# A change to a kernel

A Trainium2 kernel in raw Bass. Each change is traced through the code before it is run; then its result is given, and at the end why.

## The inputs

From the reference program:

~~~python
kernel_name = 'mk_macaron_d1_jaxref_r4_9d5a06'
~~~

The reference program's inputs, by name, type and shape:

~~~text
L0_attn_x: float32 [4, 1024, 256]
L0_attn_lnq_s: float32 [256]
L0_attn_lnq_b: float32 [256]
L0_attn_Wq: float32 [256, 1024]
L0_attn_bq: float32 [1024]
L0_attn_lnk_s: float32 [256]
L0_attn_lnk_b: float32 [256]
L0_attn_Wk: float32 [256, 1024]
L0_attn_bk: float32 [1024]
L0_attn_lnv_s: float32 [256]
L0_attn_lnv_b: float32 [256]
L0_attn_Wv: float32 [256, 1024]
L0_attn_bv: float32 [1024]
L0_attn_Wo: float32 [1024, 256]
L0_attn_bo: float32 [256]
L0_attn_lnm_s: float32 [256]
L0_attn_lnm_b: float32 [256]
L0_attn_W1: float32 [256, 512]
L0_attn_b1: float32 [512]
L0_attn_W2: float32 [512, 256]
L0_attn_b2: float32 [256]
L0_ffn_gate_W: float32 [256, 8]
L0_ffn_W1: float32 [8, 256, 128]
L0_ffn_b1: float32 [8, 128]
L0_ffn_W2: float32 [8, 128, 256]
L0_ffn_b2: float32 [8, 256]
L0_ffn_Ws1: float32 [256, 128]
L0_ffn_bs1: float32 [128]
L0_ffn_Ws2: float32 [128, 256]
L0_ffn_bs2: float32 [256]
L0_ffn_route_scale: float32 []
~~~

## The kernel

This version passes the check below. Parts that the changes do not touch are left out, as marked.

~~~python
from contextlib import ExitStack
import numpy as np
import concourse.bass as bass
from concourse import mybir
F32 = mybir.dt.float32
F32R = mybir.dt.float32r
U32 = mybir.dt.uint32
ALU = mybir.AluOpType
ACT = mybir.ActivationFunctionType
AX = mybir.AxisListType
P = 128
B, S, D = 4, 1024, 256
TOK = B * S
H, HD = 16, 64
AHD = H * HD
E, HID = 8, 128
NE = E + 1
MH = 2 * D
DC = D // P
BT = 512
NT = BT // P
NB = TOK // BT
# ... lines 23 to 42 left out
class Rooms:
    def __init__(self):
        self.small = Room(0, 3)
        self.loads = Room(3, 22)
        self.xin = Room(25, 8)
        self.second = Room(33, 24)
        self.first = Room(57, 48)
        self.wide = Room(105, 64)
        self.rows = Room(169, 16)
        self.tail = Room(185, 20)
        self.kept = Room(205, 2)
# ... lines 54 to 56 left out
        self.kept = {}
# ... lines 58 to 62 left out
    def sb(self, name, shape, dt=F32, room=None):
        if room is not None:
            return self.nc.alloc_sbuf_tensor_at(f"{self.tag}_{name}", shape, dt, offset=room.take(shape))
        return self.ctx.enter_context(self.nc.sbuf_tensor(f"{self.tag}_{name}", shape, dt))
    def ps(self, name, shape, bank=None):
# ... lines 68 to 74 left out
        return self.ctx.enter_context(self.nc.semaphore(f"{self.tag}_{name}"))
# ... lines 76 to 81 stand in the diff
        WHOLE.append(Whole(nc))
    whole = WHOLE[-1]
    kept = whole.kept
    rooms = Rooms()
    m = Bank(nc, whole.ctx, tag)
    if tail:
        ident = m.sb("ident", [P, P], room=rooms.kept)
        b2s = m.sb("b2s", [P, D], F32R, room=rooms.kept)
        mhalf = m.sb("mhalf", [P, NT], room=rooms.kept)
        b1 = m.sb("b1", [P, NE], room=rooms.small)
# ... lines 92 to 99 left out
        kept.update(ident=ident, b2s=b2s, mhalf=mhalf, b1=b1, gwp=gwp, rsc=rsc, iota=iota, ebase=ebase, bias=bias,
                    w1=w1_kept, w2=w2_kept, sel=sel_kept, small=rooms.small.at, last=rooms.kept.at)
        sel_in = m.sb("sel_in", [P, E * P], room=rooms.loads)
        w1_in = m.sb("w1_in", [P, DC * NE * HID], room=rooms.loads)
        w2_in = m.sb("w2_in", [P, NE * D], room=rooms.loads)
        xin = m.sb("xin", [P, 2, NT, D], room=rooms.xin)
        w2p = m.sb("w2p", [P, 2, NE * D], F32R, room=rooms.second)
        gated = m.sb("gated", [P, 3, BT], room=rooms.second)
        w1p = m.sb("w1p", [P, 2, DC * NE * HID], F32R, room=rooms.first)
        xT = m.sb("xT", [P, 2, DC, 2, BT], F32R, room=rooms.first)
        sel = m.sb("sel", [P, E * P], F32R, room=rooms.first)
        xn = m.sb("xn", [P, NT, D], room=rooms.first)
        gpad = m.sb("gpad", [P, NT, P], room=rooms.first)
        gst = m.sb("gst", [P, 2, BT], F32R, room=rooms.first)
# ... lines 114 to 120 stand in the diff
        zT = m.sb("zT", [P, DC, 2, BT], F32R, room=rooms.tail)
        qkv_s = m.sb("qkv_s", [P, DC, 2, AHD], F32R, room=rooms.wide)
# ... lines 123 to 130 left out
        HID_BANK, GBC_BANK, ACC_BANK, AUX_BANK = 0, 2, 4, 6
    else:
        rooms.small.at = kept["small"]
        rooms.tail.skip(4)
        rooms.first.skip(16)
        ident, b2s, mhalf, b1, gwp = (kept[x] for x in ("ident", "b2s", "mhalf", "b1", "gwp"))
        rsc, iota, ebase = (kept[x] for x in ("rsc", "iota", "ebase"))
        w1p = m.sb("w1p", [P, 2, DC * NE * HID], F32R, room=rooms.loads)
# ... lines 139 to 144 stand in the diff
        xT = m.sb("xT", [P, 2, DC, 2, BT], F32R, room=rooms.rows)
        xn = m.sb("xn", [P, NT, D], room=rooms.second)
        gst = m.sb("gst", [P, 2, BT], F32R, room=rooms.second)
        hp = m.sb("hp", [P, 3, 2, BT], F32R, room=rooms.first)
# ... lines 149 to 154 stand in the diff
    gl = m.sb("gl", [P, NT, E], room=rooms.small)
# ... lines 156 to 162 left out
    ga = m.sb("ga", [P, NT, E], room=rooms.small)
    gb_ = m.sb("gb_", [P, NT, E], room=rooms.small)
    ghi = m.sb("ghi", [P, NT, E], F32R, room=rooms.small)
    hid = m.ps("hid", [P, 2, BT], HID_BANK)
    gbc = m.ps("gbc", [P, 2, BT], GBC_BANK)
# ... lines 168 to 176 stand in the diff
    s = {n: m.sem(n) for n in names.split()}
# ... lines 178 to 180 left out
    def shared(e):
        return e == 0
    def weights_of(e):
        return (e - 1) % NE
# ... lines 185 to 197 stand in the diff
    def on_sync(sp):
        def first_loads():
            sp.dma_start(xin[:, 0], rows_of(src, 0)).then_inc(s["x_in"], 16)
            for to, from_ in ((ident, w["ident"]), (gw_in, w["gw"]), (iota, w["iota"]),
                              (rsc, w["rscale"].partition_broadcast(P))):
# ... lines 203 to 209 stand in the diff
            sp.dma_start(w2_in[:], w["w2"]).then_inc(s["w2_in"], 16)
            sp.dma_start(ln[:], w["ln_qkv"]).then_inc(s["qkv_in"], 16)
            sp.dma_start(c_in[:], w["c_qkv"]).then_inc(s["qkv_in"], 16)
# ... lines 213 to 225 stand in the diff
            sp.dma_start(w1p[:].bitcast(F32), kept["w1"]).then_inc(s["w1_back"], 16)
            sp.dma_start(sel[:].bitcast(F32), kept["sel"]).then_inc(s["w1_back"], 16)
        def second_back():
            sp.dma_start(w2p[:].bitcast(F32), kept["w2"]).then_inc(s["w2_back"], 16)
            sp.wait_ge(s["xn"], 1)
# ... lines 231 to 238 stand in the diff
            sp.wait_ge(s["zT_lo"], (i + 2) * DC)
# ... lines 240 to 242 left out
        def store_rows(i, to):
            sp.wait_ge(s["res"], i * 2 + 2)
            sp.dma_start(to, res[:]).then_inc(s["res_out"], 16)
# ... lines 246 to 252 stand in the diff
                again = rows_of(src, fixed(i))
            if has(i, -1):
                to = rows_of(dst, fixed(i - 1))
                if tail:
                    z_to = rows_of(tail["z"], fixed(i - 1))
            if tail and has(i, -2):
                store_zT(i - 2, zT_rows(fixed(i - 2)))
            if has(i, -1):
                sp.wait_ge(s["res"], i * 2)
            if has(i):
                sp.dma_start(xres[:], again).then_inc(s["xres"], 16)
            if has(i, -1):
                store_rows(i - 1, to)
            if has(i, 2):
                sp.wait_ge(s["xn"], i + 2)
# ... lines 268 to 273 stand in the diff
        if tail:
# ... lines 275 to 296 left out
        return dict(store_zT_ahead=lambda: store_zT(NB - 2, zT_rows(NB - 2)),
                    store_rows=lambda: store_rows(NB - 1, rows_of(dst, NB - 1)),
                    store_z=lambda: store_z(NB - 1, rows_of(tail["z"], NB - 1)),
                    store_zT=lambda: store_zT(NB - 1, zT_rows(NB - 1)))
    def on_scalar(act):
# ... lines 302 to 312 left out
        def qkv_hi(k, c):
# ... lines 314 to 320 left out
            act.activation(qkv_s[:, c, 0], qkv_in[:, k, c], ACT.Identity, scale=ln[:, k, c, 0:1])\
                .then_inc(s["qkv_hi"], 1)
# ... lines 323 to 332 stand in the diff
                act.wait_ge(s["zT_out"], i * 16 + 16)
            act.activation(zT[:, c, 0], ps, ACT.Identity).then_inc(s["zT_hi"], 1)
        def hi(i, e, first):
# ... lines 336 to 344 left out
        def body(i, par, first, last):
            for e in range(NE):
                act.wait_ge(s["hid"], i * NE + e + 1)
                if e >= 3 or not first:
                    act.wait_ge(s["h_lo"], i * NE + e - 2)
                act.activation(act_out[:, e % 3], hid[:, (par + e) % 2], ACT.Gelu,
                               bias=b1[:, weights_of(e):weights_of(e) + 1]).then_inc(s["gelu"], 1)
                if e > 0:
# ... lines 353 to 360 stand in the diff
                    zn_norm(i - 1)
                if e == 8 and tail and not first:
                    for c in range(DC):
                        zt_hi(i - 1, c, aux[:, c])
                if tail and (first or last):
                    for k, c in QKV_AT.get((first, e), ()):
                        qkv_hi(k, c)
                if tail and last and e in SUMS_AT:
                    bias_product(SUMS_AT[e])
        if tail:
# ... lines 371 to 373 left out
            act.wait_ge(s["gate_in"], 64)
# ... lines 375 to 387 stand in the diff
        else:
            whole.mlp["scalar"](act, dict(xt_hi=lambda: xt_hi(0, 0)))
            act.preload_act_table(ACT.Gelu)
        over_blocks(act, body)
        hi(NB - 1, E, False)
        return dict(z_norm=lambda: z_norm(NB - 1), zn_norm=lambda: zn_norm(NB - 1),
# ... lines 394 to 400 stand in the diff
            pool.memset(gpad[:], 0.0).then_inc(s["padded"], 1)
            pool.wait_ge(s["padded"], 1)
            pool.memset(gpad[:, :, 2 * E:LOW + E + 1:LOW - E], 1.0).then_inc(s["padded"], 1)
            pool.wait_ge(s["padded"], 2)
        def rstds(stats, ready, rstd, veps, powed, n, minus_mean=None):
# ... lines 406 to 412 left out
        def x_rstd(i):
            rstds(mv, s["stats"], rs, s["veps"], s["rstd"], i + 1)
        def z_rstds(i, which):
            n = i * 2 + which + 1
            rstds(zmv, s["z_stats"], zrs, s["z_veps"], s["z_rs"], n, zshift)
            pool.wait_ge(s["z_rs"], n)
            pool.tensor_tensor(zshift[:], zshift[:], zrs[:], ALU.mult).then_inc(s["z_rstd"], 1)
        def expneg(i):
            pool.wait_ge(s["neg"], i + 1)
# ... lines 422 to 439 stand in the diff
        return dict(z_rstds=lambda which: z_rstds(NB - 1, which))
    def on_vector(dve):
        def norm_stats(x, t6, out, bn, stats, nbn):
# ... lines 443 to 447 left out
            for t in range(NT):
# ... lines 449 to 455 stand in the diff
            if not first:
                dve.wait_ge(s["xT_ps"], i * DC)
            for t in range(NT):
# ... lines 459 to 471 stand in the diff
            dve.scalar_tensor_tensor(out=nl[:], in0=ps[:, :, 0], scalar=-1.0, in1=gl[:],
                                     op0=ALU.mult, op1=ALU.add).then_inc(s["neg"], 1)
# ... lines 474 to 494 left out
        def gates(i):
            link = linker(i * GC + 6)
            dve.tensor_tensor(ws[:], top[:, :, 0], top[:, :, 1], ALU.add)
            link(dve.tensor_copy(idf[:], idx[:]))
            link(dve.reciprocal(ws[:], ws[:]))
            for k in range(TOP):
                o = dve.tensor_tensor(wt[:, :, k], top[:, :, k], ws[:], ALU.mult)
            link(o)
            places = iota[:].unsqueeze(1).broadcast_to([P, NT, E])
            dve.tensor_tensor(ga[:], places, idf[:, :, 0:1].broadcast_to([P, NT, E]), ALU.is_equal)
            link(dve.tensor_tensor(gb_[:], places, idf[:, :, 1:2].broadcast_to([P, NT, E]), ALU.is_equal))
            dve.tensor_tensor(ga[:], ga[:], wt[:, :, 0:1].broadcast_to([P, NT, E]), ALU.mult)
            link(dve.tensor_tensor(gb_[:], gb_[:], wt[:, :, 1:2].broadcast_to([P, NT, E]), ALU.mult))
            link(dve.tensor_tensor(ga[:], ga[:], gb_[:], ALU.add))
            dve.tensor_copy(ghi[:], ga[:]).then_inc(s["gate"], 1)
            dve.wait_ge(s["gate"], (i + 1) * GC)
# ... lines 511 to 525 stand in the diff
            dve.tensor_tensor(hp[:, e % 3, 1], from_[:, e % 3], hp[:, e % 3, 0].bitcast(F32),
                              ALU.subtract).then_inc(s["h_lo"], 1)
# ... lines 528 to 546 left out
        def bias_sum(k):
            dve.wait_ge(s["scaled"], k + 1)
# ... lines 549 to 557 stand in the diff
        def qkv_bias(ps, n, which):
# ... lines 559 to 567 left out
        dve.sem_inc(s["res_out"], 16)
        if tail:
            dve.sem_inc(s["zT_lo"], DC)
            x_stats(0, 0)
            x_norm(0, 0, True)
# ... lines 573 to 587 stand in the diff
            def gates_ahead():
                dve.wait_ge(s["padded"], 2)
                choices(0)
                gates(0)
            whole.mlp["vector"](dve, dict(x_stats=lambda: x_stats(0, 0), x_norm=lambda: x_norm(0, 0, True),
                                          xt_lo=lambda: xt_lo(0, 0), neg_logits=lambda: neg_logits(0), gates=gates_ahead))
# ... lines 594 to 632 stand in the diff
                if tail and first and e == 2:
# ... lines 634 to 644 left out
        return dict(z_stats=lambda: z_stats(NB - 1), zz_stats=lambda: zz_stats(NB - 1),
# ... lines 646 to 673 stand in the diff
            if e >= 2 or not first:
                pe.wait_ge(s["gelu"], i * NE + e - 1)
            n = 0
            x = weights_of(e)
            for c in range(DC):
                for a, b in PARTS:
                    o = pe.matmul(hid[:, (par + e) % 2], w1p[:, a, (c * NE + x) * HID:(c * NE + x + 1) * HID],
                                  xT[:, par, c, b], start=(n == 0), stop=(n == 5))
# ... lines 682 to 714 stand in the diff
                for a, b in PARTS:
                    o = pe.matmul(acc[:, t], hp[:, e % 3, a, t * P:(t + 1) * P],
# ... lines 717 to 743 left out
        def body(i, par, first, last):
            for e in range(NE):
# ... lines 746 to 753 left out
                gate(i, e, par, first)
                if e >= 2:
# ... lines 756 to 773 stand in the diff
            keep_warm(20)
            transposes(0, xn, s["xn"], s["xT_ps"])
            keep_warm(22)
# ... lines 777 to 783 stand in the diff
        over_blocks(pe, body)
# ... lines 785 to 792 left out
        return dict(zT_up=zT_up, bias=later_bias)
# ... lines 794 to 814 left out
def attention_phase(nc, turns, tag, w, zT, w_split, bias, att):
    PAIRS = AHD // P
# ... lines 817 to 824 left out
    kept = whole.kept
    f = whole.ffn_sems
    m = Bank(nc, whole.ctx, tag)
    rooms = Rooms()
    rooms.kept.at = kept["last"]
    ident, bsb = kept["ident"], kept["bias"]
# ... lines 831 to 836 left out
    staged = m.sb("staged", [P, 2, BT], room=rooms.xin)
# ... lines 838 to 843 left out
    half = m.sb("half", [P, 2, BT], room=rooms.tail)
    ao = m.sb("ao", [P, 2, 2, BT], room=rooms.tail)
    pj = m.ps("pj", [P, BT], 0)
    ov = m.ps("ov", [P, BT], 1)
    tr = m.ps("tr", [P, 2, BT], 2)
    sc = m.ps("sc", [P, 2, S], 4)
# ... lines 850 to 856 stand in the diff
          STEPS + 9: ("Q", 1), STEPS + 11: ("V", 1), STEPS + 13: ("V", 2), STEPS + 15: ("V", 3)}
# ... lines 858 to 860 left out
    PER = sum(x is not None for x in PLAN)
    AHEAD = len(FIRST) + sum(x is not None for x in PLAN_FIRST) - PER
# ... lines 863 to 868 left out
        ahead = len(FIRST) if isinstance(it, int) and it == 0 else it * PER + AHEAD
# ... lines 870 to 908 left out
    def on_sync(sp, ahead):
        rest = whole.ffn["sync"](sp)
        def fixed(x):
            return x if isinstance(x, int) else sp.snap(x)
# ... lines 913 to 939 left out
        def store(it, slot, pairs):
            b, hp = pair_of(it, slot)
# ... lines 942 to 949 stand in the diff
# ... lines 950 to 1037 left out
        for n, (kind, part) in enumerate(FIRST):
# ... lines 1039 to 1109 left out
            pool.tensor_scalar(hi[0], x0, 1.0, 1.0, ALU.mult, ALU.mult).then_inc(s["head0_hi"], 1)
            pool.tensor_scalar(hi[1], x1, 1.0, 1.0, ALU.mult, ALU.mult).then_inc(s["head1_hi"], 1)
# ... lines 1112 to 1115 left out
            pool.tensor_tensor(lo[1], x1, hi[1].bitcast(F32), ALU.subtract).then_inc(s["split"], 1)
            pool.wait_ge(s["split"], n + 1)
        for n, (kind, part) in enumerate(FIRST):
# ... lines 1119 to 1121 left out
                pool.sem_inc(s["split"], 4)
# ... lines 1123 to 1128 left out
                pool.tensor_scalar(hi[0], x0, 1.0, 1.0, ALU.mult, ALU.mult).then_inc(s["head0_hi"], 1)
# ... lines 1130 to 1143 left out
        def body(it, first, last):
            for k in steps(last):
                if (k > 0 and not last) or (k == 0 and not first):
                    normalise(it * ITER + k - 1, (k - 1) % ITER)
                v = finished_at(k, first)
                if v and v[2] % 4 == 3:
                    pool.wait_ge(s["ov_read"], it * BLOCKS + v[2] + 1)
                    pool.wait_ge(s["half"], it * BLOCKS + v[2] + 1)
                    pool.tensor_tensor(ao[:, v[0]], ao[:, v[0]], half[:], ALU.add).then_inc(s["att"], 1)
                if k > 0 or not first:
                    lows(it, k - 1) if k > 0 else lows(it - 1, ITER - 1)
                if not last and piece_at(it, k):
                    kind, part, n, slot = piece_at(it, k)
                    if kind == "V":
                        values_hi(part, n, slot, alike(it, k, "V"))
                    else:
                        pool.wait_ge(s["normed"], it * ITER + k)
                        heads_hi(kind, part, n, slot, (k // STEPS + 1) % 2, alike(it, k, kind))
                if first and k in (1, 3):
                    rest["z_rstds"](k // 3)
                if ends(it) and k >= STEPS:
                    ahead["weights"](k - STEPS)
        over_iterations(pool, body)
    def on_vector(dve, ahead):
        rest = whole.ffn["vector"](dve)
        for n, (kind, part) in enumerate(FIRST):
            if kind != "V":
# ... lines 1171 to 1178 stand in the diff
                v = finished_at(k, first)
# ... lines 1180 to 1250 left out
        for n, (kind, part) in enumerate(FIRST):
# ... lines 1252 to 1333 left out
    whole.att = dict(sync=on_sync, scalar=on_scalar, gpsimd=on_gpsimd, vector=on_vector, tensor=on_tensor)
    whole.att_sems = s
def mlp_phase(nc, turns, tag, w, att, z, x1, x2):
    PAIRS = AHD // P
    HP = PAIRS // 2
    HC = MH // P
    PARTS = ((0, 0), (0, 1), (1, 0))
    whole = WHOLE[-1]
    kept = whole.kept
    f, a = whole.ffn_sems, whole.att_sems
    m = Bank(nc, whole.ctx, tag)
    rooms = Rooms()
    rooms.kept.at = kept["last"]
    ident, mhalf = kept["ident"], kept["mhalf"]
    ln = m.sb("ln", [P, DC, 2], room=rooms.kept)
    b1_in = m.sb("b1_in", [P, HC], room=rooms.kept)
    b1 = m.sb("b1", [P, HC], room=rooms.kept)
    st6 = m.sb("st6", [P, NT, 6], room=rooms.kept)
    mv = m.sb("mv", [P, NT, 2], room=rooms.kept)
    rs = m.sb("rs", [P, NT], room=rooms.kept)
    shift = m.sb("shift", [P, NT], room=rooms.kept)
    wo_in = m.sb("wo_in", [P, PAIRS, D], room=rooms.loads)
    w1_in = m.sb("w1_in", [P, DC, MH], room=rooms.loads)
    w2_in = m.sb("w2_in", [P, HC, D], room=rooms.loads)
# ... lines 1358 to 1361 left out
    xin = m.sb("xin", [P, 2, NT, D], room=rooms.first)
# ... lines 1363 to 1369 left out
    act_out = m.sb("act_out", [P, HC, BT], room=rooms.wide)
# ... lines 1371 to 1375 left out
    hn = m.sb("hn", [P, NT, D], room=rooms.second)
    w2 = m.sb("w2", [P, 2, HC, D], F32R, room=rooms.second)
    res = m.sb("res", [P, NT, D], room=rooms.tail)
    rooms.tail.skip(8)
    zin = m.sb("zin", [P, 2, NT, D], room=rooms.tail)
    hT_ps = m.ps("hT_ps", [P, DC, BT], 0)
    hid = m.ps("hid", [P, 2, BT], 2)
# ... lines 1383 to 1390 stand in the diff
        with eng.Fori(0, (NB - 4) // 2) as it:
# ... lines 1392 to 1395 left out
    def has(i, ahead=0):
        return not isinstance(i, int) or 0 <= i + ahead < NB
    def on_sync(sp, ahead):
        def fixed(i):
            return i if isinstance(i, int) else sp.snap(i)
        def rows_of(ap, i):
            return ap.rearrange("(n t p) d -> n p t d", t=NT, p=P)[bass.ds(i, 1)].rearrange("n p t d -> p (n t) d")
# ... lines 1403 to 1429 left out
        for half in range(2):
# ... lines 1431 to 1486 left out
        for half in range(2):
            att_hi(1, 1, half)
        def body(i, par):
            if has(i, -1):
                gelu(i - 1, 0)
                for hc in range(1, HC):
                    gelu(i - 1, hc)
                    hid_hi(i - 1, hc - 1)
                hid_hi(i - 1, HC - 1)
            if has(i):
                act.wait_ge(s["rstd"], i + 1)
                if has(i, -1):
                    act.wait_ge(s["hT_ps"], i * DC)
                for t in range(NT):
                    o = act.activation(hn[:, t], h[:, t], ACT.Identity, bias=shift[:, t:t + 1], scale=rs[:, t:t + 1])
                o.then_inc(s["hn"], 1)
            if has(i, 2):
                att_hi(i + 2, par, 0)
            if isinstance(i, int) and i == NB - 1:
                ahead["xt_hi"]()
            if has(i):
                hT_hi(i)
            if has(i, 2):
                att_hi(i + 2, par, 1)
        over_steps(act, body)
    def on_gpsimd(pool, ahead):
# ... lines 1513 to 1522 left out
        def weights(n):
# ... lines 1524 to 1529 left out
                pool.tensor_scalar(wo[:, 0, g], wo_in[:, g], 1.0, 1.0, ALU.mult, ALU.mult).then_inc(s["w_hi"], 1)
# ... lines 1531 to 1538 left out
                pool.tensor_scalar(w2[:, 0], w2_in[:], 1.0, 1.0, ALU.mult, ALU.mult).then_inc(s["w_hi"], 1)
            if n == 6:
                pool.wait_ge(s["w_hi"], 3)
                pool.tensor_tensor(w2[:, 1], w2_in[:], w2[:, 0].bitcast(F32), ALU.subtract).then_inc(s["w_ready"], 1)
            if n == 8:
# ... lines 1544 to 1555 stand in the diff
        whole.att["gpsimd"](pool, dict(weights=weights))
        def body(i, par):
            if isinstance(i, int) and i == NB - 3:
                ahead["pad"]()
            if has(i):
                x_bias(i, par)
                if has(i, -1):
                    pool.wait_ge(s["hn"], i)
                pool.wait_ge(s["stats"], i + 1)
# ... lines 1565 to 1573 stand in the diff
            if has(i, 1):
                z_bias(i + 1, 1 - par)
            if isinstance(i, int) and i == NB - 2:
                ahead["x_rstd"]()
            if isinstance(i, int) and i == NB - 1:
                ahead["expneg"]()
        over_steps(pool, body)
    def on_vector(dve, ahead):
# ... lines 1582 to 1586 left out
        def hid_lo(i, hc):
            dve.wait_ge(s["hid_hi"], i * HC + hc + 1)
            dve.tensor_tensor(hid_s[:, hc, 1], act_out[:, hc], hid_s[:, hc, 0].bitcast(F32),
# ... lines 1590 to 1596 stand in the diff
            att_lo(1, 1, half)
# ... lines 1598 to 1637 left out
                dve.tensor_tensor(res[:], acc[:], xin[:, 1 - par], ALU.add).then_inc(s["res"], 1)
# ... lines 1639 to 1708 left out
    whole.mlp = dict(sync=on_sync, scalar=on_scalar, gpsimd=on_gpsimd, vector=on_vector, tensor=on_tensor, res=s["res"])
# ... lines 1710 to 1721 left out
        return nc.dram_tensor(name, shape, dt, kind="Internal").ap()
# ... lines 1723 to 1734 left out
    sel = _np.zeros((P, E, P), _np.float32)
    for e in range(E):
        sel[e, e] = sel[E + e, e] = 1.0
    give("sel", sel.reshape(P, E * P))
    rows = _np.zeros((P, 2), _np.float32)
# ... lines 1740 to 1756 left out
    att = scratch("att", (AHD // P, P, TOK))
# ... lines 1758 to 1765 left out
~~~

## The check

Each version is built for the chip and then run in the instruction-level simulator with its race detector on. The run must end, and the outputs must be finite and agree with the reference within bounds. A version can fail by a data race, a semaphore race, a deadlock, NaN or inf, wrong values, a read of memory that it has not written, or a refusal by the build. The simulator fills memory that was never written with NaN and refuses most reads of bytes that still belong to an earlier tile. The race detector takes semaphore waits and drains, with what follows from them, as order. Queue order serves between TensorE's matmuls and transposes, except in the row-tile case below; on another engine it does not order a compute instruction's write after an earlier compute instruction's read, whatever the distance. It also counts as data races, when nothing orders them, two engines on one PSUM bank and 32-partition quadrant, reads included; two matmuls from different row tiles of one tiling mode into one bank and quadrant; and two Pool instructions in which different Q7 cores both read or both write the same 16 partitions, the cores being counted from each operand's start partition. A wait on an engine's compute instruction covers its earlier compute instructions. Most reads of SBUF or PSUM bytes last written under another tensor's name are refused, padding included.

## Change 1, to the kernel above

~~~diff
--- before.py
+++ after.py
@@ -76,6 +76,7 @@
 def ffn_phase(nc, turns, tag, src, dst, w, tail):
     PAIRS = AHD // P
     LOW = 32
+    EXACT = 64
     AT_ONCE = 1
     QS = float(D) ** -0.5
     if tail:
@@ -114,7 +115,9 @@
         hp = m.sb("hp", [P, 3, 2, BT], F32R, room=rooms.wide)
         act_out = m.sb("act_out", [P, 3, BT], room=rooms.wide)
         b2_in = m.sb("b2_in", [P, D], room=rooms.wide)
-        xres = m.sb("xres", [P, NT, D], room=rooms.rows)
+        xres = m.sb("xres", [P, NT, D], room=rooms.wide)
+        gB = m.sb("gB", [P, E, BT], room=rooms.rows)
+        gf = m.sb("gf", [P, BT], room=Rooms().loads)
         res = m.sb("res", [P, NT, D], room=rooms.tail)
         zz = m.sb("zz", [P, NT, D], room=rooms.tail)
         zn = m.sb("zn", [P, NT, D], room=rooms.tail)
@@ -139,6 +142,8 @@
         w2p = m.sb("w2p", [P, 2, NE * D], F32R, room=rooms.wide)
         xres = m.sb("xres", [P, NT, D], room=rooms.wide)
         res = m.sb("res", [P, NT, D], room=rooms.wide)
+        gB = m.sb("gB", [P, E, BT], room=rooms.wide)
+        gf = m.sb("gf", [P, BT], room=rooms.wide)
         sel = m.sb("sel", [P, E * P], F32R, room=rooms.tail)
         gpad = m.sb("gpad", [P, NT, P], room=rooms.tail)
         xin = m.sb("xin", [P, 2, NT, D], room=rooms.xin)
@@ -149,6 +154,7 @@
         act_out = m.sb("act_out", [P, 3, BT], room=rooms.first)
         gated = m.sb("gated", [P, 3, BT], room=rooms.first)
         HID_BANK, GBC_BANK, ACC_BANK, AUX_BANK = 2, 0, 6, 4
+    gate_rows = nc.dram_tensor(f"{tag}_gate_rows", (E, BT), F32, kind="Internal").ap()
     st6 = m.sb("st6", [P, NT, 6], room=rooms.small)
     mv = m.sb("mv", [P, NT, 2], room=rooms.small)
     rs = m.sb("rs", [P, NT], room=rooms.small)
@@ -168,9 +174,10 @@
     acc = m.ps("acc", [P, NT, D], ACC_BANK)
     aux = m.ps("aux", [P, 2, BT], AUX_BANK)
     names = ("veps x_in xres bn stats rstd xn xT_ps xT_hi xT_lo logits neg expneg "
-             "gate gpad gT_ps gst hid gelu gbc gated h_hi h_lo out res res_out padded")
+             "gate gpad gT_ps gst hid gelu gbc gated h_hi h_lo out res res_out padded "
+             "gf gates_out gates_in0 gates_in1")
     if tail:
-        names += " gate_in w1_in w2_in zeroed gw_hi w1_hi w2_hi sel gw_lo w1_lo w2_lo b2_hi b2_stack kept"
+        names += " gate_in w1_in w2_in gw_hi w_hi rounded gw_lo w_lo b2_stack kept"
         names += " z_veps z_bn z_stats z_rs z_rstd z zn zT_ps zT_hi zT_lo zT_out z_out qkv_in v_in sel_in scaled summed qs qkv_hi qkv_lo qkv_out bias_ps bias"
     else:
         names += " w1_back w2_back"
@@ -185,13 +192,22 @@
     QKV_AT = {(True, 3): ((0, 0),), (True, 5): ((0, 1),), (True, 8): ((1, 0), (1, 1)),
               (False, 0): ((2, 0),), (False, 1): ((2, 1),)}
     SUMS_AT = {4: 0, 6: 1, 7: 2}
-    def later(first):
-        return 2 if tail and first else 0
+    STEADY = dict(up_x=0, logits=1, neg=2, choices=4, gates=5, up_gates=6, gf=7, stack=7)
+    FIRST = dict(norm=2, up_x=3, logits=4, neg=5, choices=7, gates=7, up_gates=8, gf=8, stack=8) if tail else \
+        dict(stats=0, norm=1, up_x=2, logits=3, neg=4, choices=6, gates=7, up_gates=8, gf=8, stack=8)
+    def now(what, e, first):
+        return (FIRST if first else STEADY).get(what) == e
+    def has(i, ahead=0):
+        return not isinstance(i, int) or 0 <= i + ahead < NB
+    def up_bank(first):
+        return aux if first else gbc
     def over_blocks(eng, body):
         body(0, 0, True, False)
-        with eng.Fori(0, (NB - 2) // 2) as it:
+        with eng.Fori(0, (NB - 4) // 2) as it:
             body(it * 2 + 1, 1, False, False)
             body(it * 2 + 2, 0, False, False)
+        body(NB - 3, 1, False, False)
+        body(NB - 2, 0, False, False)
         body(NB - 1, 1, False, True)
     def rows_of(ap, i):
         return ap.rearrange("(n t p) d -> n p t d", t=NT, p=P)[bass.ds(i, 1)].rearrange("n p t d -> p (n t) d")
@@ -203,7 +219,8 @@
                 sp.dma_start(to[:], from_).then_inc(s["gate_in"], 16)
             for to, from_ in ((b1[:], w["b1"]), (w1_in[:], w["w1"])):
                 sp.dma_start(to, from_).then_inc(s["w1_in"], 16)
-            sp.wait_ge(s["zeroed"], 1)
+            sp.dma_start(xin[:, 1], rows_of(src, 1)).then_inc(s["sel_in"], 16)
+            sp.wait_ge(s["padded"], 1)
             for at, to in ((0, E), (E, 2 * E + 1), (LOW, LOW + NE)):
                 sp.dma_start(b2_in[at:to], w["b2"][0:to - at]).then_inc(s["sel_in"], 16)
             sp.dma_start(sel_in[:], w["sel"]).then_inc(s["sel_in"], 16)
@@ -213,13 +230,11 @@
             for k in range(2):
                 sp.dma_start(qkv_in[:, k], w["w_qkv"][k]).then_inc(s["qkv_in"], 16)
             sp.dma_start(qkv_in[:, 2], w["w_qkv"][2]).then_inc(s["v_in"], 16)
-            sp.wait_ge(s["xn"], 1)
-            sp.dma_start(xin[:, 1], rows_of(src, 1)).then_inc(s["x_in"], 16)
         def keep_weights():
-            sp.wait_ge(s["w1_lo"], 1)
+            sp.wait_ge(s["w_lo"], 1)
             sp.dma_start(kept["w1"], w1p[:].bitcast(F32)).then_inc(s["kept"], 16)
             sp.dma_start(kept["sel"], sel[:].bitcast(F32)).then_inc(s["kept"], 16)
-            sp.wait_ge(s["w2_lo"], 2)
+            sp.wait_ge(s["w_lo"], 3)
             sp.dma_start(kept["w2"], w2p[:].bitcast(F32)).then_inc(s["kept"], 16)
         def weights_back():
             sp.wait_ge(whole.ffn_sems["kept"], 48)
@@ -231,8 +246,6 @@
             sp.dma_start(xin[:, 1], rows_of(src, 1)).then_inc(s["x_in"], 16)
         def rows_ahead():
             sp.dma_start(xin[:, 0], rows_of(src, 0)).then_inc(s["x_in"], 16)
-        def has(i, ahead=0):
-            return not isinstance(i, int) or 0 <= i + ahead < NB
         def fixed(i):
             return i if isinstance(i, int) else sp.snap(i)
         def store_zT(i, to):
@@ -246,7 +259,21 @@
         def store_z(i, to):
             sp.wait_ge(s["z"], i + 1)
             sp.dma_start(to, zz[:]).then_inc(s["z_out"], 16)
+        def gates_across(i, counts):
+            copied, out, used = counts
+            half = E // 2
+            sp.wait_ge(s["gf"], copied)
+            sp.dma_start(gate_rows, gf[EXACT:EXACT + E]).then_inc(s["gates_out"], 16)
+            sp.wait_ge(s["gates_out"], out)
+            for h in range(2):
+                if h == 1:
+                    sp.wait_ge(s["gated"], used)
+                sp.dma_start(gB[:, h * half:(h + 1) * half].rearrange("p e t -> p (e t)"),
+                             gate_rows[h * half:(h + 1) * half].rearrange("e t -> (e t)").unsqueeze(0).partition_broadcast(P))\
+                    .then_inc(s["gates_in%d" % h], 16)
         def body(i, par):
+            if has(i, 1):
+                counts = [fixed(n) for n in (i + 1, i * 16 + 16, i * E + E)]
             if has(i, 2):
                 ahead = rows_of(src, fixed(i + 2))
             if has(i):
@@ -268,6 +295,8 @@
                 sp.dma_start(xin[:, par], ahead).then_inc(s["x_in"], 16)
             if tail and has(i, -1):
                 store_z(i - 1, z_to)
+            if has(i, 1):
+                gates_across(i, counts)
         def store_qkv(k):
             sp.wait_ge(s["qkv_lo"], (k + 1) * DC)
             sp.dma_start(tail["w_split"][k], qkv_s[:].bitcast(F32)).then_inc(s["qkv_out"], 16)
@@ -323,10 +352,15 @@
         def bias_product(k):
             act.wait_ge(s["qkv_lo"], (k + 1) * DC)
             act.activation(qkv_in[:, k, 1], qkv_in[:, k, 1], ACT.Identity, scale=ln[:, k, 1, 1:2]).then_inc(s["scaled"], 1)
-        def xt_hi(i, par):
+        def xt_hi(i, par, ps=aux):
             for c in range(DC):
                 act.wait_ge(s["xT_ps"], i * DC + c + 1)
-                act.activation(xT[:, par, c, 0], aux[:, c], ACT.Identity).then_inc(s["xT_hi"], 1)
+                act.activation(xT[:, par, c, 0], ps[:, c], ACT.Identity).then_inc(s["xT_hi"], 1)
+        def gate_copy(i, first):
+            act.wait_ge(s["gT_ps"], i + 1)
+            if not first:
+                act.wait_ge(s["gates_out"], (i - 1) * 16)
+            act.activation(gf[EXACT:EXACT + E], up_bank(first)[EXACT:EXACT + E, 0], ACT.Identity).then_inc(s["gf"], 1)
         def zt_hi(i, c, ps):
             act.wait_ge(s["zT_ps"], i * DC + c + 1)
             if c == 0:
@@ -353,8 +387,10 @@
                     hi(i, e - 1, first)
                 elif not first:
                     hi(i - 1, E, False)
-                if e == 2 + later(first) and not last:
-                    xt_hi(i + 1, 1 - par)
+                if now("up_x", e, first) and not last:
+                    xt_hi(i + 1, 1 - par, up_bank(first))
+                if now("gf", e, first) and not last:
+                    gate_copy(i + 1, first)
                 if e == 4 and tail and not first:
                     z_norm(i - 1)
                 if e == 7 and tail and not first:
@@ -375,13 +411,13 @@
             act.activation(gwp[:, :, 0, :], gw_in[:].rearrange("p (c e) -> p c e", c=DC), ACT.Identity)\
                 .then_inc(s["gw_hi"], 1)
             act.wait_ge(s["w1_in"], 32)
-            act.activation(w1p[:, 0], w1_in[:], ACT.Identity).then_inc(s["w1_hi"], 1)
+            act.activation(w1p[:, 0], w1_in[:], ACT.Identity).then_inc(s["w_hi"], 1)
             xt_hi(0, 0)
-            act.wait_ge(s["sel_in"], 64)
-            act.activation(b2s[:], b2_in[:], ACT.Identity).then_inc(s["b2_hi"], 1)
-            act.activation(sel[:], sel_in[:], ACT.Identity).then_inc(s["sel"], 1)
+            act.wait_ge(s["sel_in"], 80)
+            act.activation(b2s[:], b2_in[:], ACT.Identity).then_inc(s["rounded"], 1)
+            act.activation(sel[:], sel_in[:], ACT.Identity).then_inc(s["rounded"], 1)
             act.wait_ge(s["w2_in"], 16)
-            act.activation(w2p[:, 0], w2_in[:], ACT.Identity).then_inc(s["w2_hi"], 1)
+            act.activation(w2p[:, 0], w2_in[:], ACT.Identity).then_inc(s["w_hi"], 1)
             act.wait_ge(s["neg"], 1)
             act.activation(nl[:], nl[:], ACT.Exp).then_inc(s["expneg"], 1)
             act.preload_act_table(ACT.Gelu)
@@ -394,7 +430,7 @@
                     zt_hi=lambda c, ps: zt_hi(NB - 1, c, ps))
     def on_gpsimd(pool):
         def first_fills():
-            pool.memset(b2_in[:], 0.0).then_inc(s["zeroed"], 1)
+            pool.memset(b2_in[:], 0.0)
             pool.memset(mhalf[:], -0.5)
             pool.memset(ebase[:], E_NUM)
         def pad():
@@ -422,18 +458,20 @@
             pool.tensor_tensor(nl[:].rearrange("p t e -> p (t e)"), ebase[:],
                                nl[:].rearrange("p t e -> p (t e)"), ALU.pow).then_inc(s["expneg"], 1)
         def body(i, par, first, last):
-            if not last:
-                x_rstd(i + 1)
-            if tail and not first:
-                z_rstds(i - 1, 0)
+            if first and not tail:
+                x_rstd(1)
             if not last:
                 expneg(i + 1)
             if tail and not first:
+                z_rstds(i - 1, 0)
                 z_rstds(i - 1, 1)
+            if has(i, 2):
+                x_rstd(i + 2)
         if tail:
             first_fills()
             pad()
             x_rstd(0)
+            x_rstd(1)
         else:
             whole.mlp["gpsimd"](pool, dict(pad=pad, x_rstd=lambda: x_rstd(0), expneg=lambda: expneg(0)))
         over_blocks(pool, body)
@@ -449,7 +487,10 @@
                 o = dve.bn_aggr(out[:, t], t6[:, t])
             o.then_inc(stats, 1)
         def x_stats(i, par):
-            dve.wait_ge(s["x_in"], i * 16 + 16)
+            if tail and isinstance(i, int) and i == 1:
+                dve.wait_ge(s["sel_in"], 80)
+            else:
+                dve.wait_ge(s["x_in"], (i - 1) * 16 + 16 if tail and not (isinstance(i, int) and i == 0) else i * 16 + 16)
             norm_stats(xin[:, par], st6, mv, s["bn"], s["stats"], i + 1)
         def x_norm(i, par, first):
             dve.wait_ge(s["rstd"], i + 1)
@@ -459,13 +500,13 @@
                 o = dve.tensor_scalar(xn[:, t], xin[:, par, t], mv[:, t, 0:1], rs[:, t:t + 1],
                                       ALU.subtract, ALU.mult)
             o.then_inc(s["xn"], 1)
-        def xt_lo(i, par):
+        def xt_lo(i, par, ps=aux):
             for c in range(DC):
                 dve.wait_ge(s["xT_hi"], i * DC + c + 1)
-                dve.tensor_tensor(xT[:, par, c, 1], aux[:, c], xT[:, par, c, 0].bitcast(F32),
+                dve.tensor_tensor(xT[:, par, c, 1], ps[:, c], xT[:, par, c, 0].bitcast(F32),
                                   ALU.subtract).then_inc(s["xT_lo"], 1)
-        def neg_logits(i):
-            ps = aux[:, 0, 0:NT * 2 * E].rearrange("p (t k e) -> p t k e", t=NT, k=2)
+        def neg_logits(i, bank=aux):
+            ps = bank[:, 0, 0:NT * 2 * E].rearrange("p (t k e) -> p t k e", t=NT, k=2)
             dve.wait_ge(s["logits"], i + 1)
             dve.tensor_scalar(gl[:], ps[:, :, 1], -1.0, None, ALU.mult).then_inc(s["gate"], 1)
             dve.wait_ge(s["gate"], i * GC + 1)
@@ -511,15 +552,20 @@
             g = ghi[:].bitcast(F32)
             dve.tensor_copy(gpad[:, :, 0:E], g)
             dve.tensor_copy(gpad[:, :, LOW:LOW + E], g)
+            dve.tensor_copy(gpad[:, :, EXACT:EXACT + E], ga[:])
             dve.tensor_tensor(gpad[:, :, E:2 * E], ga[:], g, ALU.subtract).then_inc(s["gpad"], 1)
-        def gate_stack(i, par):
+        def gate_stack(i, par, bank):
             dve.wait_ge(s["gT_ps"], i + 1)
-            dve.tensor_copy(gst[:, par], aux[:, 0]).then_inc(s["gst"], 1)
-        def gating(i, e):
+            dve.tensor_copy(gst[:, par], bank[:, 0]).then_inc(s["gst"], 1)
+        def gating(i, e, first):
             dve.wait_ge(s["gelu"], i * NE + e + 1)
-            dve.wait_ge(s["gbc"], i * E + e)
-            dve.tensor_tensor(gated[:, e % 3], gbc[:, (e - 1) % 2], act_out[:, e % 3],
-                              ALU.mult).then_inc(s["gated"], 1)
+            if first:
+                dve.wait_ge(s["gbc"], e)
+                gate = gbc[:, (e - 1) % 2]
+            else:
+                dve.wait_ge(s["gates_in%d" % ((e - 1) // (E // 2))], i * 16)
+                gate = gB[:, e - 1]
+            dve.tensor_tensor(gated[:, e % 3], gate, act_out[:, e % 3], ALU.mult).then_inc(s["gated"], 1)
         def lo(i, e):
             dve.wait_ge(s["h_hi"], i * NE + e + 1)
             from_ = act_out if shared(e) else gated
@@ -549,9 +595,9 @@
             dve.scalar_tensor_tensor(out=qkv_in[:, k, 0], in0=qkv_in[:, k, 0], scalar=ln[:, k, 0, 1:2], in1=qkv_in[:, k, 1],
                                      op0=ALU.mult, op1=ALU.add).then_inc(s["summed"], 1)
         def w2_low(which):
-            dve.wait_ge(s["w2_hi"], 1)
+            dve.wait_ge(s["w_hi"], 2)
             dve.tensor_tensor(w2p[:, 1, which], w2_in[:, which], w2p[:, 0, which].bitcast(F32), ALU.subtract)\
-                .then_inc(s["w2_lo"], 1)
+                .then_inc(s["w_lo"], 1)
         def zt_lo(i, c, ps):
             dve.wait_ge(s["zT_hi"], i * DC + c + 1)
             dve.tensor_tensor(zT[:, c, 1], ps, zT[:, c, 0].bitcast(F32), ALU.subtract).then_inc(s["zT_lo"], 1)
@@ -573,15 +619,16 @@
             dve.wait_ge(s["gw_hi"], 1)
             dve.tensor_tensor(gwp[:, :, 1, :], gw_in[:].rearrange("p (c e) -> p c e", c=DC),
                               gwp[:, :, 0, :].bitcast(F32), ALU.subtract).then_inc(s["gw_lo"], 1)
+            x_stats(1, 1)
             xt_lo(0, 0)
-            dve.wait_ge(s["w1_hi"], 1)
-            dve.tensor_tensor(w1p[:, 1], w1_in[:], w1p[:, 0].bitcast(F32), ALU.subtract).then_inc(s["w1_lo"], 1)
+            dve.wait_ge(s["w_hi"], 1)
+            dve.tensor_tensor(w1p[:, 1], w1_in[:], w1p[:, 0].bitcast(F32), ALU.subtract).then_inc(s["w_lo"], 1)
             neg_logits(0)
             dve.wait_ge(s["padded"], 2)
             choices(0)
             gates(0)
             lo(0, 0)
-            dve.wait_ge(s["b2_hi"], 1)
+            dve.wait_ge(s["rounded"], 1)
             low = slice(LOW, 2 * LOW)
             dve.tensor_tensor(b2s[low], b2_in[low], b2s[low].bitcast(F32), ALU.subtract).then_inc(s["b2_stack"], 1)
         else:
@@ -594,39 +641,46 @@
         def body(i, par, first, last):
             for e in range(NE):
                 if not shared(e):
-                    gating(i, e)
+                    gating(i, e, first)
                 if e == 1 and not first:
                     result(i - 1)
                 if e > 0 and not (tail and first and e == 1):
                     lo(i, e - 1)
                 elif e == 0 and not first:
                     lo(i - 1, NE - 1)
-                if e == 0:
-                    gate_stack(i, par)
+                if e == 0 and first:
+                    gate_stack(0, 0, aux)
                 if tail and first and e == 0:
                     qkv_bias(gbc[:, 1], 1, FIRST_BIAS)
                     w2_low(slice((NE - 1) * D, NE * D))
                 if tail and first and e == 1:
                     w2_low(slice(0, (NE - 1) * D))
                 if not last:
-                    if e == 0 + later(first):
+                    if now("stats", e, first):
                         x_stats(i + 1, 1 - par)
-                    if e == 1 + later(first):
+                    if now("norm", e, first):
                         x_norm(i + 1, 1 - par, False)
-                    if e == 2 + later(first):
-                        xt_lo(i + 1, 1 - par)
-                    if e == 4 + later(first):
-                        neg_logits(i + 1)
+                    if now("up_x", e, first):
+                        xt_lo(i + 1, 1 - par, up_bank(first))
+                    if now("neg", e, first):
+                        neg_logits(i + 1, up_bank(first))
                 if tail and not first:
                     if e == 3:
                         z_stats(i - 1)
                     if e == 5:
                         zz_stats(i - 1)
                 if not last:
-                    if e == 7 + later(first) // 2:
+                    if now("choices", e, first):
                         choices(i + 1)
+                    if now("gates", e, first):
+                        gates(i + 1)
+                    if now("stack", e, first):
+                        gate_stack(i + 1, 1 - par, up_bank(first))
+                if has(i, 2):
+                    if e == 7:
+                        x_stats(i + 2, par)
                     if e == 8:
-                        gates(i + 1)
+                        x_norm(i + 2, par, False)
                 if tail and not first and e == 8:
                     for c in range(DC):
                         zt_lo(i - 1, c, aux[:, c])
@@ -646,28 +700,28 @@
                     bias=lambda ps: qkv_bias(ps, 2, LATER_BIAS),
                     zt_lo=lambda c, ps: zt_lo(NB - 1, c, ps))
     def on_tensor(pe):
-        def transposes(i, from_, ready, done):
+        def transposes(i, from_, ready, done, ps=aux):
             pe.wait_ge(ready, i + 1)
             for c in range(DC):
                 for t in range(NT):
-                    o = pe.transpose(aux[:, c, t * P:(t + 1) * P], from_[:, t, c * P:(c + 1) * P], ident[:])
+                    o = pe.transpose(ps[:, c, t * P:(t + 1) * P], from_[:, t, c * P:(c + 1) * P], ident[:])
                 o.then_inc(done, 1)
-        def logits(i, par):
+        def logits(i, par, bank=aux):
             pe.wait_ge(s["xT_lo"], i * DC + DC)
             for t in range(NT):
                 for c in range(DC):
                     for k in range(2):
                         n = 2 * E if k == 0 else E
-                        o = pe.matmul(aux[:, 0, t * 2 * E:t * 2 * E + n],
+                        o = pe.matmul(bank[:, 0, t * 2 * E:t * 2 * E + n],
                                       xT[:, par, c, k, t * P:(t + 1) * P],
                                       gwp[:, c].rearrange("p k e -> p (k e)")[:, 0:n],
                                       start=(t == 0 and c == 0 and k == 0), stop=(c == DC - 1 and k == 1),
                                       skip_group_check=True)
             o.then_inc(s["logits"], 1)
-        def gates_up(i):
+        def gates_up(i, bank=aux):
             pe.wait_ge(s["gpad"], i + 1)
             for t in range(NT):
-                o = pe.transpose(aux[:, 0, t * P:(t + 1) * P], gpad[:, t], ident[:])
+                o = pe.transpose(bank[:, 0, t * P:(t + 1) * P], gpad[:, t], ident[:])
             o.then_inc(s["gT_ps"], 1)
         PARTS = ((0, 0), (0, 1), (1, 0))
         def first_layer(i, e, par, first):
@@ -682,33 +736,34 @@
                     n += 1
             o.then_inc(s["hid"], 1)
         def gate(i, e, par, first):
-            if shared(e):
+            if shared(e) or not first:
                 return
             if e == 1:
                 pe.wait_ge(s["gst"], i + 1)
-                if tail and first:
-                    pe.wait_ge(s["sel"], 1)
+                if tail:
+                    pe.wait_ge(s["rounded"], 2)
             if tail and first and e == 2:
                 pe.wait_ge(s["bias"], 2)
-            if e >= 3 or not first:
-                pe.wait_ge(s["gated"], i * E + e - 2)
+            if e >= 3:
+                pe.wait_ge(s["gated"], e - 2)
             pe.matmul(gbc[:, (e - 1) % 2], sel[:, (e - 1) * P:e * P], gst[:, par],
                       start=True, stop=True).then_inc(s["gbc"], 1)
         def second_layer(i, e, par, first):
             if e == 0:
                 if first and tail:
-                    pe.wait_ge(s["w2_lo"], 1)
+                    pe.wait_ge(s["w_lo"], 2)
                     pe.wait_ge(s["b2_stack"], 1)
                 elif first:
                     pe.wait_ge(s["w2_back"], 16)
                     pe.wait_ge(whole.mlp["res"], NB)
+                pe.wait_ge(s["gst"], i + 1)
                 for t in range(NT):
                     if not first and t % 2 == 0:
                         pe.wait_ge(s["res"], i * 2 - 1 + t // 2)
                     pe.matmul(acc[:, t], gst[:, par, t * P:(t + 1) * P], b2s[:],
                               start=(t % 2 == 0), stop=False, skip_group_check=True)
             if first and tail and e == 1:
-                pe.wait_ge(s["w2_lo"], 2)
+                pe.wait_ge(s["w_lo"], 3)
             pe.wait_ge(s["h_lo"], i * NE + e + 1)
             x = weights_of(e)
             for t in range(NT):
@@ -756,18 +811,19 @@
                     second_layer(i, e - 2, par, first)
                 elif not first:
                     second_layer(i - 1, E - 1 + e, 1 - par, False)
-                if e == 0 and not first:
-                    if tail:
-                        pe.wait_ge(s["zT_lo"], (i - 1) * DC + 1)
-                    gates_up(i)
                 if not last:
-                    if e == 2 + later(first):
-                        transposes(i + 1, xn, s["xn"], s["xT_ps"])
-                    if e == 3 + later(first):
-                        logits(i + 1, 1 - par)
+                    if now("up_x", e, first):
+                        if not first:
+                            pe.wait_ge(s["gated"], i * E)
+                            pe.wait_ge(s["gst"], i + 1)
+                            pe.wait_ge(s["gf"], i)
+                        transposes(i + 1, xn, s["xn"], s["xT_ps"], up_bank(first))
+                    if now("logits", e, first):
+                        logits(i + 1, 1 - par, up_bank(first))
+                    if now("up_gates", e, first):
+                        gates_up(i + 1, up_bank(first))
                 if e == 8 and tail and not first:
-                    if not last:
-                        pe.wait_ge(s["neg"], i + 2)
+                    pe.wait_ge(s["zT_lo"], i * DC)
                     transposes(i - 1, zn, s["zn"], s["zT_ps"])
         if tail:
             pe.wait_ge(s["gate_in"], 64)
@@ -777,7 +833,7 @@
             pe.wait_ge(s["gw_lo"], 1)
             logits(0, 0)
             keep_warm(6)
-            pe.wait_ge(s["w1_lo"], 1)
+            pe.wait_ge(s["w_lo"], 1)
         else:
             whole.mlp["tensor"](pe, dict(transposes=lambda: transposes(0, xn, s["xn"], s["xT_ps"]), logits=lambda: logits(0, 0)))
             pe.wait_ge(s["w1_back"], 32)
@@ -850,7 +906,7 @@
     kept.update(last=rooms.kept.at, pj=pj)
     s = {n: m.sem(n) for n in (
         "z_in wqk_in wv_in v_in k_dup sc masked negmax exp rden normed tr tr_hi tr_lo "
-        "pj staged head0_hi head1_hi head0_lo v_hi first_split split pv half ov_read att att_out").split()}
+        "pj staged head0_hi head1_hi v_hi first_split split pv half ov_read att att_out").split()}
     FIRST = [("K", 0), ("K", 1), ("Q", 0), ("Q", 1), ("V", 0)]
     AT = {1: ("K", 0), 3: ("K", 1), 5: ("Q", 0), 9: ("Q", 1),
           STEPS + 1: ("K", 0), STEPS + 3: ("K", 1), STEPS + 5: ("Q", 0), STEPS + 7: ("V", 0),
@@ -942,8 +998,7 @@
             to = att[bass.ds(fixed(hp), 1), :, bass.ds(fixed(b * S), S)].rearrange("g p t -> p (g t)")
             sp.wait_ge(s["att"], pairs)
             sp.dma_start(to, ao[:, slot].rearrange("p h t -> p (h t)")).then_inc(s["att_out"], 16)
-        sp.wait_ge(f["w1_lo"], 1)
-        sp.wait_ge(f["w2_lo"], 2)
+        sp.wait_ge(f["w_lo"], 3)
         sp.wait_ge(f["qkv_out"], 16 * 3)
         sp.wait_ge(f["kept"], 16 * 3)
         load_wqk(0, 0)
@@ -1171,8 +1226,8 @@
                 xs, hi, lo = parts_of(kind, part, n % 2, 0)
                 for x in range(2):
                     dve.wait_ge(s["head%d_hi" % x], n + 1)
-                    dve.tensor_tensor(lo[x], xs[x], hi[x].bitcast(F32), ALU.subtract)\
-                        .then_inc(s["first_split" if x else "head0_lo"], 1)
+                    o = dve.tensor_tensor(lo[x], xs[x], hi[x].bitcast(F32), ALU.subtract)
+                o.then_inc(s["first_split"], 1)
         def body(it, first, last):
             for k in steps(last):
                 u = it * ITER + k
@@ -1383,8 +1438,8 @@
     proj = m.ps("proj", [P, NT, D], 4)
     acc = m.ps("acc", [P, NT, D], 6)
     s = {n: m.sem(n) for n in (
-        "w_in w1_scaled w_hi w_ready b1_ps b1 att_in0 att_in1 att_hi att_lo z_in x_in zb x_b proj h bn stats "
-        "veps powed rstd hn hT_ps hT_hi hT_lo hid gelu hid_hi hid_lo acc x_h res res_out").split()}
+        "w_in w_hi w_ready b1_ps att_in0 att_in1 att_hi att_lo z_in x_in zb x_b proj h bn stats "
+        "veps rstd hn hT_ps hT_hi hT_lo hid gelu hid_hi hid_lo acc x_h res res_out").split()}
     NW = 7
     def over_steps(eng, body):
         body(0, 0)
@@ -1544,12 +1599,12 @@
                 pool.wait_ge(s["b1_ps"], 1)
                 for c in range(DC):
                     o = pool.tensor_scalar(w1_in[:, c], w1_in[:, c], ln[:, c, 0:1], 1.0, ALU.mult, ALU.mult)
-                o.then_inc(s["w1_scaled"], 1)
+                o.then_inc(s["w_hi"], 1)
             if n == 9:
-                pool.wait_ge(s["w1_scaled"], 1)
+                pool.wait_ge(s["w_hi"], 4)
                 pool.tensor_scalar(w1[:, 0], w1_in[:], 1.0, 1.0, ALU.mult, ALU.mult).then_inc(s["w_hi"], 1)
             if n == 10:
-                pool.wait_ge(s["w_hi"], 4)
+                pool.wait_ge(s["w_hi"], 5)
                 pool.tensor_tensor(w1[:, 1], w1_in[:], w1[:, 0].bitcast(F32), ALU.subtract).then_inc(s["w_ready"], 1)
             if n == 12:
                 z_bias(0, 0)
@@ -1565,9 +1620,9 @@
                 stand_alone(pool, turns)
                 pool.tensor_scalar(shift[:], mv[:, :, 0], -1.0, 0.0, ALU.mult, ALU.add)
                 pool.tensor_scalar(rs[:], mv[:, :, 1], EPS, None, ALU.add).then_inc(s["veps"], 1)
-                pool.wait_ge(s["veps"], i + 1)
-                pool.tensor_tensor(rs[:], rs[:], mhalf[:], ALU.pow).then_inc(s["powed"], 1)
-                pool.wait_ge(s["powed"], i + 1)
+                pool.wait_ge(s["veps"], i * 2 + 1)
+                pool.tensor_tensor(rs[:], rs[:], mhalf[:], ALU.pow).then_inc(s["veps"], 1)
+                pool.wait_ge(s["veps"], i * 2 + 2)
                 pool.tensor_tensor(shift[:], shift[:], rs[:], ALU.mult).then_inc(s["rstd"], 1)
                 pool.wait_ge(s["x_b"], i + 1)
                 pool.tensor_tensor(xin[:, par], xin[:, par], h[:], ALU.add).then_inc(s["x_h"], 1)
@@ -1590,7 +1645,7 @@
                               ALU.subtract).then_inc(s["hid_lo"], 1)
         def first_bias():
             dve.wait_ge(s["b1_ps"], 1)
-            dve.tensor_tensor(b1[:], kept["pj"][:, 0:HC], b1_in[:], ALU.add).then_inc(s["b1"], 1)
+            dve.tensor_tensor(b1[:], kept["pj"][:, 0:HC], b1_in[:], ALU.add)
         whole.att["vector"](dve, dict(b1=first_bias, att_lo=lambda half: att_lo(0, 0, half)))
         dve.sem_inc(s["res_out"], 16)
         for half in range(2):
~~~

### Trace

1. The diff in order.
 - Constant `EXACT = 64` is added.
 - Tail branch: `xres` moves from rows to wide. `gB` (16 KiB) takes rows, and `gf` (2 KiB) starts at the loads offset through a fresh `Rooms()`.
 - Other branch: `gB` and `gf` are appended to wide.
 - New DRAM `gate_rows` and semaphores `gf gates_out gates_in0 gates_in1`; several weight semaphores merge into `w_hi`, `w_lo`, `rounded`.
 - A schedule table (`FIRST`, `STEADY`, `now`, `up_bank`); the loop drops to (NB-4)//2 with two peeled bodies.
 - Sync: `xin[:, 1]` is loaded early under `sel_in`; `gates_across` is added.
 - Scalar: `xt_hi` takes a bank; `gate_copy` is added.
 - Pool: the `zeroed` increment is dropped, the body reordered, `x_rstd` runs two ahead.
 - Vector: columns 64..71 of `gpad` are filled; `gate_stack` takes a bank; `gating` reads `gB` after block 0; stats and norm run two blocks ahead.
 - Tensor: `gate` serves block 0 only; transposes, logits and `gates_up` use `gbc` in steady blocks.
 - Attention and MLP: `head0_lo`, `b1`, `w1_scaled`, `powed` are merged away.

2. Space. Tail rows is 16 KiB and `gB` is 8*512*4 = 16384 bytes, an exact fit. `gf` covers the first 2 KiB of `sel_in` (4 KiB). In the other branch the printed wide sum is 18+4+4+16+2 = 44 of 64 KiB. The full tail wide total includes left-out lines and cannot be formed.

3. Is `sel_in` still being read when `gf` is first written? `sel_in` is last read by the activation that raises `rounded` to 2. Tensor waits `rounded` 2 at e=1 of block 0, and `gates_up(1)` follows on Tensor. `gate_copy(1)` waits `gT_ps` 2, so that chain orders the overwrite.

4. `b2_in` memset without an increment: Sync waits `padded` 1, the next counted Pool memset, and a wait on a Pool compute instruction covers the earlier ones. `sel_in` reaches 16+48+16 = 80, matching both waits of 80.

5. `x_in` in the tail: block 0 gives 16, block 2 gives 32. `x_stats(2)` waits (2-1)*16+16 = 32. Without the tail, blocks 0, 1, 2 give 48 = 2*16+16. Both agree.

6. `mv` and `rs` two ahead: `x_stats(1,1)` rewrites `mv` after `x_norm(0)` has read it. The aggregate sits behind the `bn` count, though the wait itself is in left-out lines. Pool's `x_rstd(1)` waits `stats` 2, which follows `x_norm(0)` on Vector, so `rs` is free.

7. Loop: NB = 8 gives bodies 0, (1,2), (3,4), 5, 6, 7. With `has(i, 2)` true for a register i up to 4, the largest block whose stats and norm run there is 6, and body 5 takes block 7; Sync drives its own `body` in left-out lines.

8. `gates_across(0)`: waits `gf` 1, stores, waits `gates_out` 16, fills half 0, waits `gated` 8, fills half 1. Block 1 gating waits `gates_in0` 16 and `gates_in1` 16. Can half 0 be overwritten early for a middle body i=3? `gf` 4 follows `gT_ps` 5, which follows `gpad` 5, produced by `gates(4)` at e=5, after gatings e=1..5 issued. The `gate` waits inside `gates` cover those gatings, so entries 0..3 are free. `gf` reuse: `gate_copy(4)` waits `gates_out` 48, that is, three stores finished.

9. Extra gate rows: `gst` now holds gates in partitions 64..71 too. `sel` is nonzero only in rows e and E+e, and `b2s` is zero there because `b2_in` is memset to 0 and loaded only below partition 41. Products are unchanged.

10. `gbc` reuse on Tensor at e=0, i=1: waits `gated` 8, `gst` 2, `gf` 1. These cover the old gate reads and both readers of the preceding transposed gates. `aux` at e=8 waits `zT_lo` i*DC, which with the initial DC means `zt_lo(i-2)` is done; at i=1 the e=0 waits already cover `aux`. No cycle appears.

11. Two readers of the transposed gates. Scalar: `act.wait_ge(s["gT_ps"], i + 1)`, then `act.activation(gf[EXACT:EXACT + E], up_bank(first)[EXACT:EXACT + E, 0], ...)`. Vector: `dve.wait_ge(s["gT_ps"], i + 1)`, then `dve.tensor_copy(gst[:, par], bank[:, 0])`. Both take bank half 0 of `aux` in block 0, of `gbc` later. Vector covers partitions 0..127, Scalar 64..71, so they share quadrant 64..95 of one bank. Does anything put one after the other?

12. Block 0, e=8: `FIRST` has `gf=8, stack=8`. Scalar runs Gelu 8, `hi(7)`, then `gate_copy(1)` waiting only `gT_ps` 2 (`first` skips the `gates_out` wait). Vector runs `gating(8)` after `gelu` 9, `lo(7)` after `h_hi` 8, then `gate_stack(1)` waiting `gT_ps` 2. Those Vector waits reach Scalar instructions issued before `gate_copy`, never the copy itself. Nothing printed on Scalar before the copy waits `gst` 2, and the `gf` count is awaited only by Sync and Tensor. Left-out `hi(7)` would need a count that Vector raises only after `gate_stack(1)`; it feeds `lo(7)`, which precedes that copy on Vector, so such a wait would hang.

13. A middle block, i=3, e=7: `STEADY` has `gf=7, stack=7`. Scalar waits `gT_ps` 5 and `gates_out` 48; Vector waits `gT_ps` 5. The same gap stands. By contrast, `xt_hi` and `xt_lo` share a bank safely because `xt_lo` waits `xT_hi`. The Trainium skill's PSUM page states that ScalarE and VectorE reads of one bank and quadrant raise a collision, reads against reads included, and the check counts it as a race.

14. Merged semaphores. MLP `w_hi` runs 3, 4, 5 on Pool alone; `veps` gives 2i+1 and 2i+2; `w_lo` comes from Vector alone. `b1` loses its count, yet Gelu waits `hid`, which depends on later Vector work. No earlier failure shows.

15. Weighing: counts, loops and reuse hold where printed. The unordered Scalar and Vector reads of one PSUM bank and quadrant occur from block 0 of the first phase on every schedule. The forecast is a data race reported as a PSUM bank conflict between `gate_copy` and `gate_stack`.

Verdict before the run: it fails with a data race (chance of passing: 5 in 100).

### Result

The version failed with a data race.

~~~text
PsumBankConflict: PSUM bank conflict (core 0): DVE READ(f_aux) and the earlier Activation READ(f_aux) both use PSUM bank 6, partitions 64-95, and nothing orders them: the earlier instruction is Activation instruction #30 and engine DVE is only synchronized with Activation instructions through #29.
Prior Instruction I-904 : ACT Activation wait:S[f_gT_ps]>=2 out=[dt.float32@f_gf_75_set+32768:[[512, 8], [1, 512]]] in=[dt.float32@f_aux_set+65536:[[1024, 8], [1, 512]], 0, 1, 0] func=ActivationFunctionType.Identity  update:S[f_gf]++1
Current Instruction I-4765 : DVE TensorCopy wait:S[f_gT_ps]>=2 out=[dt.float32r@f_gst_69_set+512:[[1024, 128], [1, 512]]] in=[dt.float32@f_aux_set:[[1024, 128], [1, 512]]]  update:S[f_gst]++1
~~~

## Trying a fix

Steps 11 and 12 found this: Activation I-904 is `gate_copy(1)`, raising `f_gf`; DVE I-4765 is `gate_stack(1)`. Both wait only `f_gT_ps` 2 and read bank 6, partitions 64-95. Vector's knowledge stops at Activation #29; the copy is #30. `gate_stack` must wait `gf`, in every block.

~~~diff
--- before.py
+++ after.py
@@ -557,4 +557,6 @@
         def gate_stack(i, par, bank):
             dve.wait_ge(s["gT_ps"], i + 1)
+            if not (isinstance(i, int) and i == 0):
+                dve.wait_ge(s["gf"], i)
             dve.tensor_copy(gst[:, par], bank[:, 0]).then_inc(s["gst"], 1)
         def gating(i, e, first):
~~~

`gate_copy(i)` raises `gf` to i, so `gate_stack(i)` now follows it; block 0's own stack has no copy. Scalar's copy needs earlier Vector work and `gates_out` from the preceding block, so no cycle appears. The `gst` 8 wait on Tensor now also covers copy 7, which no Tensor `gf` wait reached. The next `gf` increment follows Vector's `gpad`. The risk is a hidden fault in the moved tiles or left-out lines, less likely than a pass. Chance of passing: 75 in 100.

The patched version passed the check.

The pass bears out the cause and the forecast; the patched version was not run on a chip. The patch cures the fault: Vector's copy of the gates starts only once Scalar's has completed. It gives up the overlap of those two reads, which the shared bank and quadrant forbid, and keeps the whole change. Vector now also stands behind whatever holds Scalar's copy, its `gates_out` wait included. From `gate_stack(1)` on, the kept `gT_ps` wait is implied by the `gf` wait. The try's "must wait `gf`, in every block" asks too much: `gate_stack(0)` needs no such wait, and by the printed code the order could also run the other way, with `gate_copy(i)` waiting `gst` i + 1. That variant was not run.

## Why change 1 failed

The rule comes from the check: two engines on one PSUM bank and quadrant, reads included, must be ordered, and a shared wait on the producer does not order its readers. Before the change `gate_stack` alone read the transposed gates. On a chip the hazard is real when the reads overlap: the Trainium skill's PSUM page reports `PSUM_COLLISION` and wrong data for a ScalarE read against a VectorE read.

The trace in hindsight. The trace's forecast was right. Steps 11 and 12 decided it: the shared bank and quadrant, then the missing order at e = 8 of block 0. The middle-block gap in step 13 follows from the code, but the first run stopped before it; the wait in the patched version covers it too. Steps 6, 7 and 14 lean partly on left-out lines (the body of `rstds`, Sync's driving of `body`, the guards of the earlier `w_hi` increments). Step 12 argues soundly past the left-out `hi`. The pass of the patched version shows no later failure behind this one in the simulator.

To carry over. When a change adds an access by another engine to a PSUM bank and 32-partition quadrant already in use, check that waits order the two accesses, directly or through a chain, even when both only read; a shared wait on the producer orders neither reader against the other.
